# A change to a kernel

A Trainium2 kernel in raw Bass. Each change is traced through the code before it is run; then its result is given, and at the end why.

## The inputs

From the reference program:

~~~python
kernel_name = 'mk_adj_ffn_d1_adj_r2_70d53b'
~~~

The reference program's inputs, by name, type and shape:

~~~text
x: float32 [16, 512, 128]
adj: float32 [16, 512, 512]
L0_gnn_w_se: float32 [3, 128]
L0_gnn_b_se: float32 [3]
L0_gnn_conv1_w: float32 [128, 128, 1]
L0_gnn_bn1_g: float32 [128]
L0_gnn_bn1_b: float32 [128]
L0_gnn_bn1_m: float32 [128]
L0_gnn_bn1_v: float32 [128]
L0_gnn_conv2_w: float32 [128, 128, 17]
L0_gnn_bn2_g: float32 [128]
L0_gnn_bn2_b: float32 [128]
L0_gnn_bn2_m: float32 [128]
L0_gnn_bn2_v: float32 [128]
L0_gnn_w_msg: float32 [128, 128]
L0_gnn_b_msg: float32 [128]
L0_gnn_w_ih: float32 [384, 256]
L0_gnn_b_ih: float32 [384]
L0_gnn_w_hh: float32 [384, 128]
L0_gnn_b_hh: float32 [384]
L0_ffn_gamma: float32 [128]
L0_ffn_beta: float32 [128]
L0_ffn_Wr: float32 [128, 8]
L0_ffn_br: float32 [8]
L0_ffn_W1: float32 [8, 128, 256]
L0_ffn_b1: float32 [8, 256]
L0_ffn_W2: float32 [8, 256, 128]
L0_ffn_b2: float32 [8, 128]
~~~

## The kernel

This version passes the check below. Parts that the changes do not touch are left out, as marked.

~~~python
from contextlib import ExitStack
import numpy as np
import concourse.bass as bass
from concourse import mybir
F32 = mybir.dt.float32
F32R = mybir.dt.float32r
U32 = mybir.dt.uint32
I32 = mybir.dt.int32
ALU = mybir.AluOpType
ACT = mybir.ActivationFunctionType
AX = mybir.AxisListType
P = 128
GRAPHS = 16
NODES = 512
NT = NODES // P
TOKENS = GRAPHS * NODES
TAPS = 17
# ... lines 18 to 20 left out
EXPERTS = 8
HALVES = 2
TOP = 2
EPS = 1e-5
# ... lines 25 to 37 stand in the diff
R_W = P
R_ID = P + EXPERTS
DUMMY = EXPERTS * REGION
# ... lines 41 to 44 left out
TAPS_B = TAPS // 2
IH = CONV_B + TAPS_B
HH = IH + 6
# ... lines 48 to 53 left out
HALF = NODES // 2
# ... lines 55 to 63 left out
C_IOTA = C_DV + 1
C_HALF = C_IOTA + EXPERTS + 1
# ... lines 66 to 68 left out
C_STEP = C_TID + NT
C_TRI8 = C_STEP + LAST
C_OH = C_TRI8 + EXPERTS * EXPERTS
CCOLS = C_OH + EXPERTS * EXPERTS
W1COLS = 4 * P
X_B1 = 2 * P
# ... lines 75 to 80 stand in the diff
DENSE_STEPS = 9
AT_SUM, AT_NORM, AT_ROUTE = 1, 6, 9
TAB_STEPS = 16
LAST_STEPS = 15
# ... lines 85 to 107 left out
def gnn_moe(nc, x, adj_t, weights, vectors, consts, pads, routed, w1_all, w2_all, out):
    x_v = x.rearrange("g (t p) d -> g p t d", p=P)
    adj_v = adj_t.rearrange("g (t p) n -> g p t n", p=P)
    out_v = out[0:TOKENS, :].rearrange("(g t p) d -> g p t d", p=P, t=NT)
    with ExitStack() as ctx:
        def sb(name, shape, dt=F32):
            return ctx.enter_context(nc.sbuf_tensor(name, shape, dt))
        def bank(name):
            return ctx.enter_context(nc.psum_tensor(name, [P, 512], F32))
        def sem(name):
            return ctx.enter_context(nc.semaphore(name))
# ... lines 119 to 129 left out
        w2_t = [sb(f"w2_t{i}", [P, XCOLS]) for i in range(RING)]
# ... lines 131 to 146 left out
        cst = sb("cst", [P, CCOLS])
# ... lines 148 to 151 left out
        x_ln = sb("x_ln", [P, NT, P])
# ... lines 153 to 155 left out
        mv = sb("mv", [P, 2, NT, 2])
# ... lines 157 to 162 stand in the diff
        xlT_h = sb("xlT_h", [P, NODES], F32R)
        xlT_l = sb("xlT_l", [P, NODES], F32R)
# ... lines 165 to 178 left out
        both = tz[:, 0:HALF]
# ... lines 180 to 182 left out
        xc = nn
# ... lines 184 to 186 left out
        row = sb("row", [P, NT, ROW])
# ... lines 188 to 201 left out
        at_u = sb("at_u", [P, NT * 2], U32)
        t_c = sb("t_c", [1, EXPERTS], I32)
        t_q = sb("t_q", [1, EXPERTS], I32)
        t_a = sb("t_a", [1, EXPERTS])
        t_d = sb("t_d", [1, EXPERTS])
        t_tri = sb("t_tri", [1, EXPERTS, EXPERTS])
        t_cum = sb("t_cum", [1, EXPERTS])
        t_z = sb("t_z", [1, EXPERTS + 1])
        t_le = sb("t_le", [1, LAST, EXPERTS])
        t_e = sb("t_e", [1, LAST])
        t_oh = sb("t_oh", [1, LAST, EXPERTS + 1])
        t_s = sb("t_s", [1, LAST])
        t_mc = sb("t_mc", [1, EXPERTS + 1])
        t_tk = sb("t_tk", [1, EXPERTS])
# ... lines 216 to 218 left out
        parts = {
            "first": (SE, 3, w_raw[:, (TAPS + TAPS_B) * P:(TAPS + TAPS_B + 3) * P]),
            "conv_s": (CONV_S, TAPS_B, w_raw[:, TAPS * P:(TAPS + TAPS_B) * P]),
            "conv_a": (CONV_A, TAPS_A, w_raw[:, 0:TAPS_A * P]),
            "conv_b": (CONV_B, TAPS_B, w_raw[:, TAPS_A * P:TAPS * P]),
            "gates": (IH, 9, gates_raw[:]),
        }
        G0, G1, G2, H0, H1, Y, C2, M = (bank(n) for n in ("G0", "G1", "G2", "H0", "H1", "Y", "C2", "M"))
# ... lines 227 to 229 left out
        w_loaded, w_hi_done, w_lo_done = (
            {name: sem(f"{what}_{name}") for name in parts} for what in ("w_loaded", "w_hi", "w_lo"))
        vec_loaded, cst_loaded = sem("vec_loaded"), sem("cst_loaded")
        conv_summed = sem("conv_summed")
        zeroed, rows_set = sem("zeroed"), sem("rows_set")
# ... lines 235 to 239 left out
        x_ln_loaded, x_res_loaded, adj_loaded, out_set, rows_out = map(
            sem, ("x_ln_loaded", "x_res_loaded", "adj_loaded", "out_set", "rows_out"))
# ... lines 242 to 246 left out
        xnT_f32, xlT_f32, h1_f32, s_f32, msg_f32, msg_done, gap_tanh, uv_hi, exp_done = map(
            sem, ("xnT_f32", "xlT_f32", "h1_f32", "s_f32", "msg_f32", "msg_done", "gap_tanh", "uv_hi", "exp_done"))
        both_f32, xc_hi, nmp_hi, r_tanh, z_tanh, gh_f32, n_tanh = map(
            sem, ("both_f32", "xc_hi", "nmp_hi", "r_tanh", "z_tanh", "gh_f32", "n_tanh"))
        ln1_step, xl_ready, ln2_step, nb_done, xn_ready, x1_ready, rstd = map(
            sem, ("ln1_step", "xl_ready", "ln2_step", "nb_done", "xn_ready", "x1_ready", "rstd"))
        xlT_hi, xlT_split, odd_hi, odd_split = map(sem, ("xlT_hi", "xlT_split", "odd_hi", "odd_split"))
        rt_step, uv_split, a_prod, xc_pre, xc_split = map(
# ... lines 255 to 260 stand in the diff
        xt_in = [sem(f"xt_in{i}") for i in range(RING)]
        w1_in = [sem(f"w1_in{i}") for i in range(RING)]
        w2_in = [sem(f"w2_in{i}") for i in range(RING)]
        pe_xtT, xT_hi, xT_split, pe_h, gelu_done, pe_y, yT_done, pe_yT, own_step, own_done, y_done, added = map(
# ... lines 265 to 270 left out
        def is_graph(g, n):
# ... lines 272 to 282 stand in the diff
            return ROUTER_STEPS * min(d, ROUTED) + DENSE_STEPS * max(0, d - ROUTED)
# ... lines 284 to 295 left out
        def bank_set(m):
            return 0 if m < STREAMED else m % 2
        def is_tile(item):
# ... lines 299 to 307 stand in the diff
            def load(name):
                first, blocks, raw = parts[name]
# ... lines 310 to 312 left out
            sp.dma_start(cst[:], consts).then_inc(cst_loaded, 16)
            for name in ("first", "conv_a", "conv_b"):
# ... lines 315 to 320 stand in the diff
            sp.dma_start(routed[DUMMY:DUMMY + SLOTS * TILE, :], pads).then_inc(pads_stored, 16)
            sp.dma_start(out[TOKENS:TOKENS + TILE, :], pads[0:TILE, 0:P]).then_inc(out_set, 16)
            def tile_loads(j, at, e):
                sp.dma_start(xt[j][:], routed[bass.ds(at, TILE), :].rearrange("(t p) c -> p t c", p=P)).then_inc(
                    xt_in[j], 16)
                sp.dma_start(w1_t[j][:].bitcast(F32), w1_all[bass.ds(e, 1), :, :].rearrange("e p h -> p (e h)")).then_inc(
                    w1_in[j], 16)
                sp.dma_start(w2_t[j][:], w2_all[bass.ds(e, 1), :, :].rearrange("e p h -> p (e h)")).then_inc(w2_in[j], 16)
            def choice(table, i):
                at = sp.value_load(t_start[table][0:1, i:i + 1], min_val=0, max_val=DUMMY + (SLOTS - 1) * TILE)
                e = sp.value_load(t_expert[table][0:1, i:i + 1], min_val=0, max_val=EXPERTS - 1)
                return at, e
            def dense_loads(k):
                if k >= 2:
                    sp.wait_ge(pe_y, last_of_load(k - 2) + 1)
                    sp.wait_ge(yT_done, last_of_load(k - 2) + 1)
# ... lines 337 to 349 stand in the diff
                    sp.dma_start(w2_all.rearrange("e p h -> p e h"), w2_s[:]).then_inc(w12_stored, 16)
                if tail:
# ... lines 352 to 356 left out
                    sp.dma_start(adj[:], adj_v[g + 1]).then_inc(adj_loaded, 16)
# ... lines 358 to 380 stand in the diff
            sp.wait_ge(rows_out, 16 * NT * TOP * ROUTED)
            sp.wait_ge(pads_stored, 16 * (EXPERTS + 1))
            def last_loads(n):
# ... lines 384 to 397 stand in the diff
            sp.wait_ge(out_set, 16 * (GRAPHS + 1))
            sp.wait_ge(added, 16 * TT * (STREAMED + LAST))
        @block.tensor
        def _(pe):
            ident = cst[:, C_ID:C_ID + P]
            def product(psum, w, rhs_h, rhs_l, start=True, stop=True):
                pe.matmul(psum, hi(w), rhs_h, start=start, stop=False)
                pe.matmul(psum, hi(w), rhs_l, start=False, stop=False)
                return pe.matmul(psum, lo(w), rhs_h, start=False, stop=stop)
# ... lines 407 to 421 left out
            def conv_diff(a, b):
                for k in range(a, b):
                    h, i = divmod(k, TAPS_A)
                    last = product(C2[:, h * HALF:(h + 1) * HALF], CONV_A + k, cv_h[:, h, i:i + HALF],
                                   cv_l[:, h, i:i + HALF], start=(i == 0), stop=(k in (TAPS_A - 1, TAPS - 1)))
                if b == TAPS:
                    last.then_inc(pe_conv2, 1)
            def dist(j):
                pe.matmul(DIST[j][:], u_s[:, j * P:(j + 1) * P], v_s[:], start=True, stop=True).then_inc(pe_dist, 1)
            def turn(n, j, loads, s=0, free=1):
                pe.wait_ge(xt_in[j], loads)
                if n > 0:
                    pe.wait_ge(xT_split, n + 1 - free)
                row_transposes(XT[s], xt[j], TT).then_inc(pe_xtT, 1)
# ... lines 436 to 442 left out
            def hidden(n, j, loads, m=None):
                m = n if m is None else m
                pe.wait_ge(xT_split, n + 1)
                pe.wait_ge(w1_in[j], loads)
                if m > 0:
                    pe.wait_ge(gelu_done, m if m <= STREAMED else m - 1)
                hidden_products(HID[bank_set(m)], w1_t[j], xT_h[n % 2][:], xT_l[n % 2][:])
# ... lines 450 to 463 left out
            def back(m):
                pe.wait_ge(yT_done, m + 1)
                for t in range(TT):
                    last = pe.transpose(YO[bank_set(m)][:, TILE + t * P:TILE + (t + 1) * P],
                                        yT[m % 2][:, t * P:(t + 1) * P], ident)
                last.then_inc(pe_yT, 1)
            def first(g):
                pe.wait_ge(xlT_split, g + 1)
                if not is_graph(g, 0):
                    pe.wait_ge(nmp_split, g)
                product(G0[:], CONV1, xlT_h[:], xlT_l[:]).then_inc(pe_conv1, 1)
            def head(g):
                if not is_graph(g, 0):
                    pe.wait_ge(r_tanh, g)
                product(G2[:], SE, xlT_h[:], xlT_l[:]).then_inc(pe_s, 1)
# ... lines 479 to 497 stand in the diff
# ... lines 498 to 501 left out
                if is_graph(g, 0):
                    pe.wait_ge(w_lo_done["conv_s"], 1)
                    pe.wait_ge(w_lo_done["conv_a"], 1)
                pe.wait_ge(odd_split, g + 1)
                conv_sum(0, 5)
                if tail:
                    pe.wait_ge(gru_step, 3 * d + 3)
# ... lines 509 to 529 left out
# ... lines 530 to 551 stand in the diff
                tile_a(2)
                if tail:
# ... lines 554 to 575 left out
                product(G2[:], IH + 3, nm_h, nm_l, start=False).then_inc(pe_r, 1)
                product(G1[:], IH + 4, nm_h, nm_l, start=False).then_inc(pe_z, 1)
# ... lines 578 to 587 stand in the diff
                    head(g + 1)
                tile_b(3)
# ... lines 590 to 632 left out
        def _(act):
            def w_hi_part(name):
                first, blocks, raw = parts[name]
                if name == "conv_s":
                    act.wait_ge(conv_summed, 1)
                else:
                    act.wait_ge(w_loaded[name], 16)
                nc.scalar.copy(w_hi[:, first * P:(first + blocks) * P], raw).then_inc(w_hi_done[name], 1)
            def turned(n, s=0, before=None):
                act.wait_ge(pe_xtT, n + 1)
                if n >= 2:
                    act.wait_ge(pe_h, n - 1 if before is None else before + 1)
                nc.scalar.copy(xT_h[n % 2][:], XT[s][:, 0:TILE]).then_inc(xT_hi, 1)
# ... lines 646 to 675 left out
            def first(g):
                act.wait_ge(pe_conv1, g + 1)
                if not is_graph(g, 0):
# ... lines 679 to 697 stand in the diff
                nc.scalar.activation(s_f[0:64, :], G2[0:64, :], ACT.Identity, bias=vec[0:64, V_SE:V_SE + 1])
                nc.scalar.activation(s_f[64:P, :], G2[64:P, :], ACT.Square,
# ... lines 700 to 708 left out
                nc.scalar.activation(msg_f, G1[:], ACT.Relu, bias=vec[:, V_BM:V_BM + 1]).then_inc(msg_f32, 1)
                act.wait_ge(xlT_split, g + 1)
# ... lines 711 to 716 stand in the diff
                nc.scalar.activation(both, C2[:, 0:HALF], ACT.Identity, scale=dv[:, D_SC2:D_SC2 + 1],
                                     bias=dv[:, D_BI2:D_BI2 + 1]).then_inc(both_f32, 1)
# ... lines 719 to 724 left out
                if is_graph(g, 0):
# ... lines 726 to 739 stand in the diff
                if more:
# ... lines 741 to 760 left out
# ... lines 761 to 769 stand in the diff
            run(iteration)
            d = GRAPHS - 1
# ... lines 772 to 797 left out
        def _(pool):
            def w_lo_part(name):
                first, blocks, raw = parts[name]
                cols = slice(first * P, (first + blocks) * P)
                pool.wait_ge(w_hi_done[name], 1)
                nc.gpsimd.tensor_tensor(w_lo[:, cols], raw, w_hi[:, cols].bitcast(F32),
                                        ALU.subtract).then_inc(w_lo_done[name], 1)
            def add(n, m=None):
# ... lines 806 to 809 left out
                for t in range(TT):
                    nc.gpsimd.indirect_dma_start(
# ... lines 812 to 853 stand in the diff
            pool.wait_ge(cst_loaded, 16)
            pool.wait_ge(dv_step, 1)
# ... lines 856 to 866 stand in the diff
            add(STREAMED - 1)
            pool.wait_ge(out_set, 16 * (ROUTED + 1))
# ... lines 869 to 877 stand in the diff
                first, blocks, raw = parts[name]
                cols = slice(first * P, (first + blocks) * P)
                dve.wait_ge(w_hi_done[name], 1)
                nc.vector.tensor_tensor(w_lo[:, cols], raw, w_hi[:, cols].bitcast(F32),
                                        ALU.subtract).then_inc(w_lo_done[name], 1)
# ... lines 883 to 890 left out
            def over(ap, axis, shape):
                return ap.unsqueeze(axis).broadcast_to(shape)
            def carry_wait():
                nc.vector.memset(spare[:], 0.0)
            def statistics(src, which, step, g, scale, bias):
# ... lines 896 to 903 left out
# ... lines 904 to 914 stand in the diff
                last.then_inc(xl_ready, 1)
            def split_lo(graph):
                dve.wait_ge(xlT_hi, graph + 1)
                nc.vector.tensor_tensor(xlT_l[:], M[:], xlT_h[:].bitcast(F32), ALU.subtract).then_inc(xlT_split, 1)
            def router_steps(d):
                done = [0]
                def step(instruction, wait=True):
                    done[0] += 1
                    instruction.then_inc(rt_step, 1)
                    if wait:
                        dve.wait_ge(rt_step, router_first(d) + done[0])
# ... lines 926 to 961 left out
                def place():
# ... lines 963 to 980 left out
                    step(nc.vector.tensor_copy(at_u[:], at_f[:].rearrange("p t k -> p (t k)")), wait=False)
                    assert done[0] == ROUTER_STEPS
# ... lines 983 to 1000 stand in the diff
                    s_e1 = [1, tiles, EXPERTS + 1]
                    steps = cst[0:1, C_STEP:C_STEP + tiles]
# ... lines 1003 to 1031 stand in the diff
            def table_of(d):
                return table_steps(d, LAST, 2) if d == ROUTED - 1 else table_steps(d, SLOTS, d % 2)
# ... lines 1034 to 1038 left out
            def tile_lo(n, s=0):
                dve.wait_ge(xT_hi, n + 1)
                nc.vector.tensor_tensor(xT_l[n % 2][:], XT[s][:, 0:TILE], xT_h[n % 2][:].bitcast(F32),
                                        ALU.subtract).then_inc(xT_split, 1)
# ... lines 1043 to 1075 left out
            def residual_sum(d, out_t):
# ... lines 1077 to 1082 left out
                nc.vector.scalar_tensor_tensor(out=flat(x1_of(d)), in0=out_t[:], scalar=0.5, in1=flat(x_res), op0=ALU.mult,
# ... lines 1084 to 1091 stand in the diff
                dve.wait_ge(h1_f32, g + 1)
                split(h1[:, 1:PADDED:2], cv_h[:, 2, :], cv_l[:, 2, :], odd_hi, odd_split, g)
            def differences(g):
                nc.vector.tensor_tensor(diff[:, 0, :], h1[:, 0:PADDED:2], h1[:, 1:PADDED:2], ALU.subtract)
                nc.vector.tensor_tensor(diff[:, 1, :], h1[:, 2:PADDED + 2:2], h1[:, 1:PADDED:2],
# ... lines 1097 to 1108 stand in the diff
                    nc.vector.scalar_tensor_tensor(
# ... lines 1110 to 1119 left out
                    nc.vector.tensor_copy(w2_s[:, :, X_OH:X_OH + EXPERTS],
# ... lines 1121 to 1133 stand in the diff
                operands_lo(g)
# ... lines 1135 to 1156 stand in the diff
                if more:
# ... lines 1158 to 1169 left out
                nc.vector.tensor_tensor(nm_l, G0[:], nm_h.bitcast(F32), ALU.subtract).then_inc(nmp_split, 1)
                tile_split(3)
# ... lines 1172 to 1178 stand in the diff
                nc.vector.scalar_tensor_tensor(out=tr[:], in0=tr[:], scalar=1.0, in1=gh[:], op0=ALU.add,
                                               op1=ALU.mult).then_inc(gate_step, 1)
                dve.wait_ge(z_tanh, g + 1)
                if tail:
# ... lines 1183 to 1188 stand in the diff
                tile_split(4)
# ... lines 1190 to 1192 left out
                nc.vector.scalar_tensor_tensor(out=tz[:], in0=tz[:], scalar=-1.0, in1=nn[:], op0=ALU.add,
# ... lines 1194 to 1201 stand in the diff
            nc.vector.memset(u_s[96:P, :].bitcast(F32), -0.5)
# ... lines 1203 to 1224 left out
            nc.vector.tensor_tensor(dv[:, D_BI1:D_BI2 + 1], vec[:, V_B1:V_B2 + 1], dv[:, D_BI1:D_BI2 + 1],
                                    ALU.subtract).then_inc(dv_step, 1)
            dve.wait_ge(cst_loaded, 16)
# ... lines 1228 to 1236 stand in the diff
            nc.vector.tensor_copy(pre[:, NT, :], cst[:, C_START:C_START + EXPERTS])
            dve.wait_ge(pe_br, 1)
# ... lines 1239 to 1248 stand in the diff
            sums = {}
            for i in range(-2, len(items) + 1):
                if i + 2 < len(items) and is_tile(items[i + 2]):
                    m, n, j, loads = items[i + 2]
                    tile_lo(n, bank_set(m))
                    own_weight(n, j, loads)
                if i >= 1:
# ... lines 1256 to 1258 left out
                    else:
                        half = (item[1], item[3])
                        dense_weigh(*item, sums.get(half))
                        sums[half] = item[0]
# ... lines 1263 to 1269 stand in the diff
                    choose(M[:, 0:NT * EXPERTS])
# ... lines 1271 to 1281 left out
    for row in S_ROWS:
# ... lines 1283 to 1306 left out
    for row in S_ROWS:
# ... lines 1308 to 1325 left out
    routed = nc.dram_tensor("routed", (DUMMY + SLOTS * TILE, ROW), F32, kind="Internal").ap()
# ... lines 1327 to 1332 left out
~~~

## The check

Each version is built for the chip and then run in the instruction-level simulator with its race detector on. The run must end, and the outputs must be finite and agree with the reference within bounds. A version can fail by a data race, a semaphore race, a deadlock, NaN or inf, wrong values, a read of memory that it has not written, or a refusal by the build. The simulator fills memory that was never written with NaN and refuses most reads of bytes that still belong to an earlier tile.

## Change 1, to the kernel above

~~~diff
--- before.py
+++ after.py
@@ -25,13 +25,15 @@
 TILE = 256
 TT = TILE // P
 SLOTS = 4
+FIRST = 4
 RING = 2 * SLOTS
 DENSE = 2
 ROUTED = GRAPHS - DENSE
 TILES = ROUTED * NODES * TOP // TILE + EXPERTS - 1
 LAST = TILES - (SLOTS * (ROUTED - 1) - (EXPERTS - 1))
-STREAMED = SLOTS * (ROUTED - 1)
-SPACED = 2
+STREAMED = SLOTS * (GRAPHS - FIRST)
+SPACED = 4
+ADD_ITEMS = 3
 TAKEN = SLOTS * TILE
 REGION = TOKENS + 4 * P
 ROW = 144
@@ -75,6 +77,8 @@
 X_B2 = X_B1 + HALVES
 X_OH = X_B2 + 1
 XCOLS = 272
+ROOT_STEPS = 3
+ROOT_MAGIC = 0x5F3759DF
 ROUTER_GAP = 3
 ROUTER_PRE = 12
 ROUTER_STEPS = 20
@@ -157,6 +161,8 @@
         ve = sb("ve", [P, 2 * NT])
         spare = sb("spare", [P, 2])
         rs = sb("rs", [P, 2 * NT])
+        rt_h = sb("rt_h", [P, 2 * NT])
+        rt_t = sb("rt_t", [P, 2 * NT])
         nb = sb("nb", [P, NT])
         xl = sb("xl", [P, NT, P])
         xlT = sb("xlT", [P, NODES])
@@ -255,6 +261,7 @@
             sem, ("rt_step", "uv_split", "a_prod", "xc_pre", "xc_split"))
         diff_f32, diff_hi, diff_split = map(sem, ("diff_f32", "diff_hi", "diff_split"))
         nmp_split, gate_step, gru_step, xc_base = map(sem, ("nmp_split", "gate_step", "gru_step", "xc_base"))
+        root_step = sem("root_step")
         tab_step, xd_hi, xd_split = map(sem, ("tab_step", "xd_hi", "xd_split"))
         wd1_in = [sem(f"wd1_in{i}") for i in range(2)]
         wd2_in = [sem(f"wd2_in{i}") for i in range(2)]
@@ -272,11 +279,9 @@
             return isinstance(g, int) and g == n
         def flat(tile):
             return tile[:, :, :].rearrange("p t d -> p (t d)")
-        def tile_of(at, j):
-            g, pair, odd = at
-            if j == SLOTS:
-                return SLOTS * (g - 2), SLOTS * odd, 16 * pair
-            return SLOTS * (g - 3) + j, SLOTS * (1 - odd) + j, 16 * (pair if odd else pair - 1)
+        def tile_of(g, j):
+            n = SLOTS * (g - FIRST) + j
+            return n, n % RING, 16 * (n // RING + 1)
         def x1_of(d):
             return x1 if d < ROUTED else x1_d[d - ROUTED]
         def router_first(d):
@@ -299,9 +304,13 @@
             return len(item) == 4
         def last_of_load(k):
             return max(item[0] for item in items if not is_tile(item) and item[4] == k)
+        def loads_in_order():
+            at = [(last_of_load(k - 2), 1, k) for k in range(2, DENSE * EXPERTS)]
+            at += [(STREAMED + ADD_ITEMS * (n - RING - STREAMED + 1), 0, n) for n in range(STREAMED, STREAMED + LAST)]
+            return [entry[1:] for entry in sorted(at)]
         def run(iteration):
             for g in range(GRAPHS):
-                iteration((g, g // 2, g % 2), tail=g > 0, more=g < GRAPHS - 1, moe=g > 2)
+                iteration(g, tail=g > 0, more=g < GRAPHS - 1, moe=g >= FIRST)
         block = ctx.enter_context(nc.Block())
         @block.sync
         def _(sp):
@@ -315,6 +324,8 @@
                 load(name)
             sp.dma_start(adj[:], adj_v[0]).then_inc(adj_loaded, 16)
             load("gates")
+            sp.wait_ge(xl_ready, 1)
+            sp.dma_start(x_ln[:], x_v[1]).then_inc(x_ln_loaded, 16)
             sp.dma_start(w1_raw[:], weights[:, W1 * P:(W1 + 16) * P]).then_inc(w1_loaded, 16)
             sp.dma_start(w2_s[:, :, 0:2 * P],
                          weights[:, W2 * P:(W2 + 16) * P].rearrange("p (e h) -> p e h", e=EXPERTS)).then_inc(w2_loaded, 16)
@@ -337,13 +348,13 @@
                 e = k % EXPERTS
                 sp.dma_start(wd1[k % 2][:].bitcast(F32), w1_all[e, :, :]).then_inc(wd1_in[k % 2], 16)
                 sp.dma_start(wd2[k % 2][:], w2_all[e, :, :]).then_inc(wd2_in[k % 2], 16)
-            def iteration(at, tail, more, moe):
-                g, pair, odd = at
+            def iteration(g, tail, more, moe):
                 d = g - 1
-                def slot(j):
-                    if g >= 4:
-                        sp.wait_ge(added, 16 * TT * (SLOTS * (g - 4) + j + 1))
-                    tile_loads(SLOTS * odd + j, *chosen[j])
+                def next_loads(j):
+                    n, slot, loads = tile_of(g + 1, j)
+                    if n >= RING:
+                        sp.wait_ge(added, 16 * TT * (n - RING + 1))
+                    tile_loads(slot, *chosen[j])
                 if g == 1:
                     sp.wait_ge(w12_ready, 2)
                     sp.dma_start(w1_all.rearrange("e p h -> p e h"), w1_s[:].bitcast(F32)).then_inc(w12_stored, 16)
@@ -358,23 +369,21 @@
                 if g < GRAPHS - 2:
                     sp.wait_ge(xl_ready, g + 2)
                     sp.dma_start(x_ln[:], x_v[g + 2]).then_inc(x_ln_loaded, 16)
-                if 2 <= g <= ROUTED:
-                    sp.wait_ge(tab_step, TAB_STEPS * (g - 1))
+                if FIRST - 1 <= g < GRAPHS - 1:
+                    sp.wait_ge(tab_step, TAB_STEPS * (g - 2))
                 sp.dma_start(x_res[:], x_v[g]).then_inc(x_res_loaded, 16)
-                if g == 2:
+                if g == FIRST - 1:
                     sp.wait_ge(w12_stored, 32)
                     sp.wait_ge(pads_stored, 16)
-                if 2 <= g <= ROUTED:
-                    chosen = [choice(odd, j) for j in range(SLOTS)]
+                if FIRST - 1 <= g < GRAPHS - 1:
+                    chosen = [choice(g % 2, j) for j in range(SLOTS)]
                     sp.wait_ge(rows_out, 16 * NT * TOP * (g - 1))
                     for j in range(SLOTS):
-                        slot(j)
-            sp.wait_ge(xl_ready, 1)
-            sp.dma_start(x_ln[:], x_v[1]).then_inc(x_ln_loaded, 16)
+                        next_loads(j)
             run(iteration)
             for k in range(2):
                 dense_loads(k)
-            sp.wait_ge(tab_step, TAB_STEPS * (ROUTED - 1) + LAST_STEPS)
+            sp.wait_ge(tab_step, TAB_STEPS * (ROUTED - 2) + LAST_STEPS)
             for e in range(EXPERTS):
                 at = sp.value_load(t_pad[0:1, e:e + 1], min_val=e * REGION, max_val=e * REGION + TOKENS)
                 sp.dma_start(routed[bass.ds(at, TILE), :], pads[0:TILE, :]).then_inc(pads_stored, 16)
@@ -384,14 +393,11 @@
                 at, e = choice(2, n - STREAMED)
                 sp.wait_ge(added, 16 * TT * (n - RING + 1))
                 tile_loads(n % RING, at, e)
-            n, k = STREAMED, 2
-            while n < STREAMED + LAST or k < DENSE * EXPERTS:
-                if n < STREAMED + LAST:
-                    last_loads(n)
-                    n += 1
-                if k < DENSE * EXPERTS and n >= STREAMED + 6:
-                    dense_loads(k)
-                    k += 1
+            for is_dense, i in loads_in_order():
+                if is_dense:
+                    dense_loads(i)
+                else:
+                    last_loads(i)
             for q in range(DENSE):
                 sp.wait_ge(y_done, last_of_load((q + 1) * EXPERTS - 1) + 1)
                 sp.dma_start(out_v[ROUTED + q], x1_d[q][:]).then_inc(out_set, 16)
@@ -479,19 +485,18 @@
                 if not is_graph(g, 0):
                     pe.wait_ge(z_tanh, g)
                 product(G1[:], MSG, xlT_h[:], xlT_l[:]).then_inc(pe_msg, 1)
-            def iteration(at, tail, more, moe):
-                g, pair, odd = at
+            def iteration(g, tail, more, moe):
                 d = g - 1
                 def tile_a(j):
                     if moe:
-                        hidden(*tile_of(at, j))
-                    if (moe and (j < SLOTS - 1 or more)) or (g == 2 and j == SLOTS - 1):
-                        turn(*tile_of(at, j + 1))
-                    if moe and not is_graph(tile_of(at, j)[0], 0):
-                        back(tile_of(at, j)[0] - 1)
+                        hidden(*tile_of(g, j))
+                    if (moe and (j < SLOTS - 1 or more)) or (g == FIRST - 1 and j == SLOTS - 1):
+                        turn(*tile_of(g, j + 1))
+                    if moe and not is_graph(tile_of(g, j)[0], 0):
+                        back(tile_of(g, j)[0] - 1)
                 def tile_b(j):
                     if moe:
-                        second(tile_of(at, j)[0], w2_t[tile_of(at, j)[1]])
+                        second(tile_of(g, j)[0], w2_t[tile_of(g, j)[1]])
                 if is_graph(g, 1):
                     pe.wait_ge(w1_loaded, 16)
                     for n in range(16):
@@ -530,22 +535,21 @@
                 pe.wait_ge(msg_done, g + 1)
                 dist(3)
                 tile_a(1)
-                conv_diff(4, 10)
+                conv_diff(4, 14)
+                tile_b(1)
+                conv_diff(14, TAPS)
                 if tail:
                     pe.wait_ge(xn_ready, d + 1)
                     pe.wait_ge(exp_done, NT * g + 3)
                     row_transposes(G0, row, NT).then_inc(pe_xnT, 1)
-                conv_diff(10, 14)
-                tile_b(1)
-                conv_diff(14, TAPS)
                 if is_graph(g, 0):
                     pe.wait_ge(w_lo_done["gates"], 1)
                 pe.wait_ge(exp_done, NT * g + NT)
+                product(G1[:], HH + 1, xlT_h[:], xlT_l[:], stop=False)
+                product(G2[:], HH, xlT_h[:], xlT_l[:], stop=False)
                 if tail:
                     pe.wait_ge(xnT_f32, d + 1)
                 product(G0[:], HH + 2, xlT_h[:], xlT_l[:]).then_inc(pe_hn, 1)
-                product(G1[:], HH + 1, xlT_h[:], xlT_l[:], stop=False)
-                product(G2[:], HH, xlT_h[:], xlT_l[:], stop=False)
                 if more:
                     pe.wait_ge(xl_ready, g + 2)
                     transposes(M, flat(xl)).then_inc(pe_xT, 1)
@@ -578,10 +582,10 @@
                 if more:
                     first(g + 1)
                 tile_a(3)
-                if tail and d < ROUTED:
-                    pe.wait_ge(tab_step, TAB_STEPS * d + 1)
-                elif tail:
-                    pe.wait_ge(rt_step, router_first(d) + 1)
+                if tail and 0 < d < ROUTED:
+                    pe.wait_ge(tab_step, TAB_STEPS * (d - 1) + 1)
+                if tail:
+                    pe.wait_ge(rt_step, router_first(d) + (ROUTER_STEPS - 2 if d < ROUTED else 1))
                 product(C2[:], IH + 2, xc_h[:], xc_l[:], stop=False)
                 product(C2[:], IH + 5, nm_h, nm_l, start=False).then_inc(pe_n, 1)
                 if more:
@@ -679,19 +683,18 @@
                     act.wait_ge(diff_split, g)
                 nc.scalar.activation(h1[:, PAD:PAD + NODES], G0[:], ACT.Relu, scale=dv[:, D_SC1:D_SC1 + 1],
                                      bias=dv[:, D_BI1:D_BI1 + 1]).then_inc(h1_f32, 1)
-            def iteration(at, tail, more, moe):
-                g, pair, odd = at
+            def iteration(g, tail, more, moe):
                 d = g - 1
                 def tile_turned(j):
-                    if (moe and (j < SLOTS or more)) or (g == 2 and j == SLOTS):
-                        turned(tile_of(at, j)[0])
+                    if (moe and (j < SLOTS or more)) or (g == FIRST - 1 and j == SLOTS):
+                        turned(tile_of(g, j)[0])
                 def tile_gelu(j):
                     if moe:
-                        n, slot, loads = tile_of(at, j)
+                        n, slot, loads = tile_of(g, j)
                         act.wait_ge(w2_in[slot], loads)
                         gelu(n, w2_t[slot])
                 def tile_results(j):
-                    n = tile_of(at, 0)[0] + j
+                    n = tile_of(g, 0)[0] + j
                     if moe and n >= 0:
                         results(n, w2_t[n % RING])
                 act.wait_ge(pe_s, g + 1)
@@ -711,6 +714,8 @@
                 if tail:
                     act.wait_ge(gru_step, 3 * d + 1)
                 nc.scalar.copy(xlT[:], M[:]).then_inc(xlT_f32, 1)
+                if is_graph(g, 0):
+                    w_hi_part("gates")
                 act.wait_ge(pe_conv_s, g + 1)
                 if tail:
                     act.wait_ge(gru_step, 3 * d + 3)
@@ -726,14 +731,14 @@
                     act.wait_ge(w1_loaded, 16)
                     nc.scalar.activation(w1_s[:, :, 0:2 * P], w1_raw[:].rearrange("p (e h) -> p e h", e=EXPERTS),
                                          ACT.Copy, scale=vec[:, V_GAMMA:V_GAMMA + 1]).then_inc(w1_hi, 1)
-                if tail:
-                    normalized_rows(d)
                 tile_gelu(1)
                 tile_turned(2)
                 if tail:
+                    normalized_rows(d)
+                tile_results(1)
+                if tail:
                     act.wait_ge(pe_xnT, d + 1)
                     nc.scalar.copy(xnT[:], G0[:]).then_inc(xnT_f32, 1)
-                tile_results(1)
                 act.wait_ge(pe_hn, g + 1)
                 nc.scalar.activation(gh[:], G0[:], ACT.Identity, scale=0.5,
                                      bias=dv[:, D_N:D_N + 1]).then_inc(gh_f32, 1)
@@ -761,9 +766,10 @@
                 act.wait_ge(gate_step, 2 * g + 2)
                 nc.scalar.activation(nn[:], tr[:], ACT.Tanh, bias=vec[:, V_IH + 2:V_IH + 3]).then_inc(n_tanh, 1)
             w_hi_part("first")
+            w_hi_part("conv_a")
             turned_hi(0)
-            for name in ("conv_s", "conv_a", "conv_b", "gates"):
-                w_hi_part(name)
+            w_hi_part("conv_s")
+            w_hi_part("conv_b")
             act.wait_ge(vec_loaded, 16)
             act.wait_ge(dv_step, 6)
             first(0)
@@ -812,42 +818,28 @@
                         out=out, out_offset=bass.IndirectOffsetOnAxis(
                             ap=xt[j][:, t, R_ID:R_ID + 1].bitcast(U32), axis=0),
                         in_=y_t[j][:, t, :], in_offset=None, compute_op=ALU.add).then_inc(added, 16)
-            def powers(a, b):
-                nc.gpsimd.tensor_tensor(rs[:, a:b], ve[:, a:b], cst[:, C_HALF:C_HALF + b - a], ALU.pow).then_inc(rstd, 1)
-            def iteration(at, tail, more, moe):
-                g, pair, odd = at
+            def iteration(g, tail, more, moe):
                 d = g - 1
                 def tile_add(j):
-                    n = tile_of(at, 0)[0] + j
+                    n = tile_of(g, 0)[0] + j
                     if moe and n >= 0:
                         add(n)
-                if more:
-                    pool.wait_ge(ln1_step, 3 * g + 6)
-                if tail:
-                    pool.wait_ge(ln2_step, 3 * d + 3)
-                powers(0 if tail else NT, 2 * NT if more else NT)
+                def rows_to_experts(a, b):
+                    for n in range(a * TOP, b * TOP):
+                        nc.gpsimd.indirect_dma_start(
+                            out=routed, out_offset=bass.IndirectOffsetOnAxis(ap=at_u[:, n:n + 1], axis=0),
+                            in_=row[:, n // TOP, :], in_offset=None).then_inc(rows_out, 16)
                 if moe:
                     pool.wait_ge(out_set, 16 * (g - 1))
                 tile_add(-1)
-                pool.wait_ge(both_f32, g + 1)
-                pool.wait_ge(xlT_f32, g + 1)
-                if tail:
-                    pool.wait_ge(gru_step, 3 * d + 3)
-                pairs = "p (m h) -> p m h"
-                nc.gpsimd.tensor_tensor(xc[:].rearrange(pairs, h=2), xlT[:].rearrange(pairs, h=2),
-                                        both.unsqueeze(2).broadcast_to([P, HALF, 2]),
-                                        ALU.add).then_inc(xc_base, 1)
                 tile_add(0)
                 tile_add(1)
                 if tail and d < ROUTED:
                     pool.wait_ge(rt_step, router_first(d) + ROUTER_STEPS)
-                    for t in range(NT):
-                        for k in range(TOP):
-                            n = t * TOP + k
-                            nc.gpsimd.indirect_dma_start(
-                                out=routed, out_offset=bass.IndirectOffsetOnAxis(ap=at_u[:, n:n + 1], axis=0),
-                                in_=row[:, t, :], in_offset=None).then_inc(rows_out, 16)
+                    rows_to_experts(0, NT // 2)
                 tile_add(2)
+                if tail and d < ROUTED:
+                    rows_to_experts(NT // 2, NT)
             nc.gpsimd.memset(row[:], 0.0).then_inc(zeroed, 1)
             nc.gpsimd.memset(h1[:, 0:PAD], 0.0)
             nc.gpsimd.memset(h1[:, PAD + NODES:], 0.0).then_inc(zeroed, 1)
@@ -856,11 +848,7 @@
             nc.gpsimd.tensor_tensor(dv[:, D_P1:D_P2 + 1], dv[:, D_P1:D_P2 + 1], cst[:, C_HALF:C_HALF + 2],
                                     ALU.pow).then_inc(dv_pow, 1)
             pool.wait_ge(ln1_step, 3)
-            powers(NT, 2 * NT)
-            pool.wait_ge(w_loaded["conv_a"], 16)
-            pool.wait_ge(w_loaded["conv_b"], 16)
-            nc.gpsimd.tensor_tensor(parts["conv_s"][2], parts["conv_a"][2][:, 0:TAPS_B * P], parts["conv_b"][2],
-                                    ALU.add).then_inc(conv_summed, 1)
+            nc.gpsimd.tensor_tensor(rs[:, NT:2 * NT], ve[:, NT:2 * NT], cst[:, C_HALF:C_HALF + NT], ALU.pow).then_inc(rstd, 1)
             w_lo_part("conv_b")
             w_lo_part("gates")
             run(iteration)
@@ -869,9 +857,6 @@
             for item in items:
                 if is_tile(item):
                     add(item[1], item[0])
-                if item[0] == STREAMED:
-                    pool.wait_ge(ln2_step, 3 * GRAPHS)
-                    powers(0, NT)
         @block.vector
         def _(dve):
             def w_lo_part(name):
@@ -904,11 +889,39 @@
                 dve.wait_ge(step, 3 * g + 2)
                 nc.vector.tensor_scalar(ve[:, which * NT:(which + 1) * NT], mv[:, which, :, 1], scale, bias, ALU.mult,
                                         ALU.add).then_inc(step, 1)
+            def roots(g, a, b):
+                first = (2 + 3 * ROOT_STEPS) * g
+                root, square, half = rs[:, a:b], rt_t[:, a:b], rt_h[:, a:b]
+                if a == 0:
+                    dve.wait_ge(ln2_step, 3 * g)
+                if b > NT:
+                    dve.wait_ge(ln1_step, 3 * g + 6)
+                nc.vector.tensor_scalar(root.bitcast(I32), ve[:, a:b].bitcast(I32), -0.5, float(ROOT_MAGIC), ALU.mult,
+                                        ALU.add).then_inc(root_step, 1)
+                nc.vector.tensor_scalar(half, ve[:, a:b], -0.5, None, ALU.mult).then_inc(root_step, 1)
+                for i in range(ROOT_STEPS):
+                    done = first + 2 + 3 * i
+                    yield
+                    dve.wait_ge(root_step, done)
+                    nc.vector.tensor_tensor(square, root, root, ALU.mult).then_inc(root_step, 1)
+                    yield
+                    dve.wait_ge(root_step, done + 1)
+                    nc.vector.tensor_tensor(square, square, half, ALU.mult).then_inc(root_step, 1)
+                    yield
+                    dve.wait_ge(root_step, done + 2)
+                    nc.vector.scalar_tensor_tensor(out=root, in0=square, scalar=1.5, in1=root, op0=ALU.add,
+                                                   op1=ALU.mult).then_inc(root_step, 1)
+                yield
+                dve.wait_ge(root_step, first + 2 + 3 * ROOT_STEPS)
+            def all_roots(g, a, b):
+                for _ in roots(g, a, b):
+                    pass
             def statistics_x(graph):
                 dve.wait_ge(x_ln_loaded, 16 * graph + 16)
                 statistics(x_ln, 1, ln1_step, graph, 1.0, EPS)
             def normalize_x(graph):
-                dve.wait_ge(rstd, graph + 1)
+                if graph == 0:
+                    dve.wait_ge(rstd, 1)
                 for t in range(NT):
                     last = nc.vector.tensor_scalar(xl[:, t, :], x_ln[:, t, :], mv[:, 1, t, 0:1],
                                                    rs[:, NT + t:NT + t + 1], ALU.subtract, ALU.mult)
@@ -983,18 +996,20 @@
                 return choose, place
             def table_steps(d, tiles, table):
                 start, expert = t_start[table], t_expert[table]
-                first = TAB_STEPS * d
+                first = TAB_STEPS * (d - 1)
                 done = [0]
                 every = tiles == LAST
-                def step(instruction, wait=True):
+                def step(instruction, wait=True, beside=None):
                     done[0] += 1
                     instruction.then_inc(tab_step, 1)
                     if wait:
+                        if beside:
+                            next(beside, None)
                         dve.wait_ge(tab_step, first + done[0])
                 def count():
                     step(nc.vector.tensor_scalar(t_c[:], COUNTS[0:1, :], float(TILE - 1) if every else 0.0, None,
                                                  ALU.add), wait=False)
-                def tables():
+                def tables(beside):
                     done[0] = 1
                     dve.wait_ge(tab_step, first + 1)
                     s_e = [1, tiles, EXPERTS]
@@ -1003,29 +1018,29 @@
                     oh, ends = t_oh[:, 0:tiles, :], t_le[:, 0:tiles, :]
                     if every:
                         step(nc.vector.tensor_scalar(t_pad[:], t_c[:], -float(TILE - 1), None, ALU.add), wait=False)
-                    step(nc.vector.tensor_scalar(t_q[:], t_c[:], -TILE, None, ALU.bitwise_and))
-                    step(nc.vector.tensor_tensor(t_a[:], t_q[:], t_d[:], ALU.subtract))
+                    step(nc.vector.tensor_scalar(t_q[:], t_c[:], -TILE, None, ALU.bitwise_and), beside=beside)
+                    step(nc.vector.tensor_tensor(t_a[:], t_q[:], t_d[:], ALU.subtract), beside=beside)
                     step(nc.vector.tensor_tensor(t_tri[:], cst[0:1, C_TRI8:C_TRI8 + 64].rearrange(
-                        "p (e f) -> p e f", f=EXPERTS), over(t_a[:], 1, [1, EXPERTS, EXPERTS]), ALU.mult))
-                    step(nc.vector.tensor_reduce(t_cum[:], t_tri[:], AX.X, ALU.add))
+                        "p (e f) -> p e f", f=EXPERTS), over(t_a[:], 1, [1, EXPERTS, EXPERTS]), ALU.mult), beside=beside)
+                    step(nc.vector.tensor_reduce(t_cum[:], t_tri[:], AX.X, ALU.add), beside=beside)
                     step(nc.vector.tensor_tensor(t_z[:, 0:EXPERTS], t_q[:], t_cum[:], ALU.subtract), wait=False)
-                    step(nc.vector.tensor_tensor(ends, over(t_cum[:], 1, s_e), over(steps, 2, s_e), ALU.is_le))
-                    step(nc.vector.tensor_reduce(t_e[:, 0:tiles], ends, AX.X, ALU.add))
+                    step(nc.vector.tensor_tensor(ends, over(t_cum[:], 1, s_e), over(steps, 2, s_e), ALU.is_le), beside=beside)
+                    step(nc.vector.tensor_reduce(t_e[:, 0:tiles], ends, AX.X, ALU.add), beside=beside)
                     step(nc.vector.tensor_scalar(expert[:], t_e[:, 0:tiles], float(EXPERTS - 1), None,
                                                  ALU.min), wait=False)
                     step(nc.vector.tensor_tensor(oh, over(cst[0:1, C_IOTA:C_IOTA + EXPERTS + 1], 1, s_e1),
-                                                 over(t_e[:, 0:tiles], 2, s_e1), ALU.is_equal))
-                    step(nc.vector.tensor_tensor(oh, oh, over(t_z[:], 1, s_e1), ALU.mult))
-                    step(nc.vector.tensor_reduce(t_s[:, 0:tiles], oh, AX.X, ALU.add))
+                                                 over(t_e[:, 0:tiles], 2, s_e1), ALU.is_equal), beside=beside)
+                    step(nc.vector.tensor_tensor(oh, oh, over(t_z[:], 1, s_e1), ALU.mult), beside=beside)
+                    step(nc.vector.tensor_reduce(t_s[:, 0:tiles], oh, AX.X, ALU.add), beside=beside)
                     if every:
-                        step(nc.vector.tensor_tensor(t_s[:, 0:tiles], t_s[:, 0:tiles], steps, ALU.add))
+                        step(nc.vector.tensor_tensor(t_s[:, 0:tiles], t_s[:, 0:tiles], steps, ALU.add), beside=beside)
                         step(nc.vector.tensor_scalar(start[:], t_s[:, 0:tiles], float(DUMMY), None, ALU.min),
                              wait=False)
                         assert done[0] == LAST_STEPS
                         return
                     step(nc.vector.tensor_tensor(start[:], t_s[:, 0:tiles], steps, ALU.add), wait=False)
-                    step(nc.vector.tensor_scalar(t_mc[:, 1:], t_cum[:], float(TAKEN), None, ALU.min))
-                    step(nc.vector.tensor_tensor(t_tk[:], t_mc[:, 1:], t_mc[:, 0:EXPERTS], ALU.subtract))
+                    step(nc.vector.tensor_scalar(t_mc[:, 1:], t_cum[:], float(TAKEN), None, ALU.min), beside=beside)
+                    step(nc.vector.tensor_tensor(t_tk[:], t_mc[:, 1:], t_mc[:, 0:EXPERTS], ALU.subtract), beside=beside)
                     step(nc.vector.tensor_tensor(t_d[:], t_d[:], t_tk[:], ALU.add), wait=False)
                     assert done[0] == TAB_STEPS
                 return count, tables
@@ -1084,8 +1099,7 @@
                                                op1=ALU.add).then_inc(x1_ready, 1)
                 dve.wait_ge(x1_ready, d + 1)
                 statistics(x1_of(d), 0, ln2_step, d, 1.0 + EPS, EPS * EPS)
-            def shift(d, powers_done):
-                dve.wait_ge(rstd, powers_done)
+            def shift(d):
                 nc.vector.scalar_tensor_tensor(out=nb[:], in0=mv[:, 0, :, 0], scalar=-1.0, in1=rs[:, 0:NT],
                                                op0=ALU.mult, op1=ALU.mult).then_inc(nb_done, 1)
             def first(g):
@@ -1097,12 +1111,11 @@
                                     ALU.subtract).then_inc(diff_f32, 1)
                 dve.wait_ge(diff_f32, g + 1)
                 split(diff[:], cv_h[:, 0:2, :], cv_l[:, 0:2, :], diff_hi, diff_split, g)
-            def iteration(at, tail, more, moe):
-                g, pair, odd = at
+            def iteration(g, tail, more, moe):
                 d = g - 1
                 if tail:
                     choose, place = router_steps(d)
-                    if d < ROUTED:
+                    if 0 < d < ROUTED:
                         count = table_of(d)[0]
                 if is_graph(g, 1):
                     dve.wait_ge(w1_hi, 1)
@@ -1121,13 +1134,13 @@
                                           cst[:, C_OH:C_OH + 64].rearrange("p (e f) -> p e f", f=EXPERTS))
                     nc.vector.memset(w2_s[:, :, X_OH + EXPERTS:], 0.0).then_inc(w12_ready, 1)
                 def tile_split(j):
-                    if (moe and (j < SLOTS or more)) or (g == 2 and j == SLOTS):
-                        tile_lo(tile_of(at, j)[0])
+                    if (moe and (j < SLOTS or more)) or (g == FIRST - 1 and j == SLOTS):
+                        tile_lo(tile_of(g, j)[0])
                 def tile_own(j):
                     if moe:
-                        own_weight(*tile_of(at, j))
+                        own_weight(*tile_of(g, j))
                 def tile_weigh(j):
-                    n = tile_of(at, 0)[0] + j
+                    n = tile_of(g, 0)[0] + j
                     if moe and n >= 0:
                         weigh(n)
                 tile_split(1)
@@ -1135,22 +1148,33 @@
                 if tail:
                     residual_sum(d, G0)
                 tile_own(0)
-                if tail:
-                    shift(d, g + 2)
+                if 1 < d <= ROUTED:
+                    of_rows = roots(g, 0, 2 * NT if more else NT)
+                    table_of(d - 1)[1](of_rows)
+                    for _ in of_rows:
+                        pass
+                else:
+                    all_roots(g, 0 if tail else NT, 2 * NT if more else NT)
+                if tail:
+                    shift(d)
+                tile_weigh(0)
                 if more:
                     normalize_x(g + 1)
                 dve.wait_ge(adj_loaded, 16 * g + 16)
                 for j in range(NT):
                     dve.wait_ge(exp_done, NT * g + j + 1)
                     nc.vector.tensor_tensor(ex[:, j, :], ex[:, j, :], adj[:, j, :], ALU.mult).then_inc(a_prod, 1)
-                tile_weigh(0)
-                if 0 < d <= ROUTED:
-                    table_of(d - 1)[1]()
                 tile_split(2)
                 tile_own(1)
+                dve.wait_ge(both_f32, g + 1)
+                dve.wait_ge(xlT_f32, g + 1)
+                if tail:
+                    dve.wait_ge(gru_step, 3 * d + 3)
+                pairs = xc[:].rearrange("p (m h) -> p m h", h=2)
+                nc.vector.tensor_tensor(pairs, xlT[:].rearrange("p (m h) -> p m h", h=2),
+                                        both.unsqueeze(2).broadcast_to([P, HALF, 2]), ALU.add).then_inc(xc_base, 1)
                 dve.wait_ge(pe_conv2, g + 1)
                 dve.wait_ge(xc_base, g + 1)
-                pairs = xc[:].rearrange("p (m h) -> p m h", h=2)
                 nc.vector.scalar_tensor_tensor(out=pairs, in0=C2[:].rearrange("p (h m) -> p m h", h=2),
                                                scalar=dv[:, D_SC2:D_SC2 + 1], in1=pairs, op0=ALU.mult,
                                                op1=ALU.add).then_inc(xc_pre, 1)
@@ -1172,7 +1196,7 @@
                 tile_own(2)
                 if tail:
                     place()
-                    if d < ROUTED:
+                    if 0 < d < ROUTED:
                         count()
                 dve.wait_ge(r_tanh, g + 1)
                 dve.wait_ge(gh_f32, g + 1)
@@ -1183,6 +1207,8 @@
                     dve.wait_ge(pe_outT, d + 1)
                 nc.vector.scalar_tensor_tensor(out=gr[:], in0=tz[:], scalar=1.0, in1=xlT[:], op0=ALU.add,
                                                op1=ALU.mult).then_inc(gru_step, 1)
+                if more:
+                    first(g + 1)
                 dve.wait_ge(pe_n, g + 1)
                 dve.wait_ge(gate_step, 2 * g + 1)
                 nc.vector.tensor_tensor(tr[:], tr[:], C2[:], ALU.add).then_inc(gate_step, 1)
@@ -1194,8 +1220,6 @@
                                                op1=ALU.mult).then_inc(gru_step, 1)
                 dve.wait_ge(gru_step, 3 * g + 2)
                 nc.vector.tensor_tensor(gr[:], gr[:], tz[:], ALU.subtract).then_inc(gru_step, 1)
-                if more:
-                    first(g + 1)
                 tile_weigh(3)
                 if more:
                     differences(g + 1)
@@ -1228,9 +1252,18 @@
             statistics_x(0)
             normalize_x(0)
             w_lo_part("first")
+            dve.wait_ge(w_loaded["conv_a"], 16)
+            dve.wait_ge(w_loaded["conv_b"], 16)
+            nc.vector.tensor_tensor(parts["conv_s"][2], parts["conv_a"][2][:, 0:TAPS_B * P], parts["conv_b"][2],
+                                    ALU.add).then_inc(conv_summed, 1)
             split_lo(0)
+            w_lo_part("conv_a")
+            dve.wait_ge(conv_summed, 1)
             w_lo_part("conv_s")
-            w_lo_part("conv_a")
+            dve.wait_ge(zeroed, 2)
+            first(0)
+            differences(0)
+            statistics_x(1)
             nc.vector.tensor_copy(tri_r[:], cst[:, C_TRI:C_TRI + P])
             nc.vector.tensor_copy(tid[:], cst[:, C_TID:C_TID + NT])
             nc.vector.tensor_copy(t_d[:], cst[0:1, C_BASE:C_BASE + EXPERTS])
@@ -1239,10 +1272,6 @@
             nc.vector.tensor_tensor(br_b[:], H0[:, 16:16 + EXPERTS], vec[:, V_BR:V_BR + EXPERTS],
                                     ALU.add).then_inc(br_set, 1)
             dve.wait_ge(br_set, 1)
-            dve.wait_ge(zeroed, 2)
-            first(0)
-            differences(0)
-            statistics_x(1)
             run(iteration)
             d = GRAPHS - 1
             choose, place = router_steps(d)
@@ -1263,7 +1292,8 @@
                 if i == AT_SUM + 1:
                     residual_sum(d, M)
                 if i == AT_SUM + 2:
-                    shift(d, GRAPHS + 2)
+                    all_roots(GRAPHS, 0, NT)
+                    shift(d)
                 if i == AT_NORM + 1:
                     dense_split(DENSE - 1)
                 if i == AT_ROUTE + 1:
~~~

### Trace

1. The diff, in order.
- Constants: `FIRST = 4`, `STREAMED = SLOTS * (GRAPHS - FIRST)`, `SPACED`, `ADD_ITEMS`, root constants; `rt_h`, `rt_t` (32 B each per partition) and `root_step`.
- `tile_of(g, j)`, `loads_in_order`, integer `g` passed to every `iteration`, `moe=g >= FIRST`.
- SP: earlier `x_ln` load of graph 1; streaming starts at g=3; tail loads sorted.
- PE: `conv_diff`, `row_transposes(G0…)` and the G1/G2 products reordered; waits before C2 changed.
- ACT: `gates` split moved into graph 0; `normalized_rows` later.
- Pool: `powers`, the conv sum and the `xc_base` add leave; row scatters split in halves.
- DVE: Newton roots, tables interleaved with them, `xc_base` add, `first(g+1)` earlier, new prologue order.

2. Does LAST=18 still cover the tail? TILES = 14·512·2/256 + 7 = 63. STREAMED falls from 52 to 48, which looks four short. Tables now run for d'=1..13, of which 12 are streamed. At table d' the rows of d'+1 graphs are counted, so at least 4(d'+1)−7 full tiles exist. Taking four per table, the total after 12 tables is at least min(48, 4(j+1)−7+4(12−j)) = 45. The rest is at most 63−45 = 18. The extra graph of delay supplies the four.

3. `tab_step`. `if 0 < d < ROUTED: count()` gives d=1..13, and `first = TAB_STEPS * (d - 1)` starts at 0. `if 1 < d <= ROUTED: … table_of(d - 1)[1](of_rows)` completes d'=1 at g=3, d'=12 at g=14, and d'=13 (LAST form) at g=15. SP at g=3 waits 16·1; at g=14 it waits 16·12; in the tail, `TAB_STEPS * (ROUTED - 2) + LAST_STEPS` = 207. The increments are 12·16+15 = 207. Parity: the table is d'%2 = (g−2)%2, and `choice(g % 2, j)` agrees.
Can the table at g overwrite one that SP still reads? SP's choices at g−2 precede its `x_res` load at g−1, while DVE's `residual_sum(d)`, which consumes that load, precedes the table at g. That position is safe as far as the printed order shows; the exact wait is left out.

4. Tile indices. g=4: n=0..3, slots 0..3, loads 16. g=5: slots 4..7. g=6: n=8, slot 0, loads 32. g=15: n=44..47, slots 4..7, loads 96. At g=3 `turn(*tile_of(3,4))` is n=0; ACT and DVE have the same `g == FIRST - 1 and j == SLOTS`. SP at g issues `tile_of(g + 1, j)` after `rows_out` 128·(g−1), thus graphs 0..g−2, which are those of table d'=g−2. For g=5, n=8 waits `added` for one tile, n−8=0, added by Pool in iteration 4. For j=3, n=11 needs tile 3, which is `tile_add(-1)` in iteration 5, before that iteration's scatters. Pool's `out_set` 16·(g−1) covers the pad and graphs 0..g−3, exactly the graphs of the tiles it adds.

5. Is the root legal and right? `root.bitcast(I32)` = −0.5·bits + magic: VectorE computes in FP32 internally and converts integers, so low bits are lost, and only the seed suffers. The result stays below 2^31. Then `half` = −0.5·ve, `square` = y², square·half, (square+1.5)·y: the Newton step. Three passes bring a seed error of a few percent to fp32 level. Eleven increments per call; g=0 ends at 11, g=15 starts at 165 and ends at 176, `all_roots(GRAPHS, 0, NT)` starts at 176. Inside, done = first+2, +5, +8, and the final wait is first+11. The Trainium skill's VectorE page says that a same-engine read-after-write is not safe without a wait; each dependent operand here has one.
Interleaving: `of_rows` yields ten times; normal tables call `next` eleven times, LAST ten times, and the trailing loop drains it. Both sequences keep their own waits, on different buffers. `ln2_step` 3g and `ln1_step` 3g+6 match the statistics counts.

6. Who waited on `rstd`? `normalize_x` now waits only for graph 0, which Pool still increments once; later reads follow the last `root_step` wait. `shift` reads `rs` after the same wait. ACT's `normalized_rows` has its wait left out; `nb_done` comes after the roots, so a wait on it suffices.

7. Prologue cycle? DVE: `w_lo_part("first")`, conv sum, `split_lo(0)`, conv_a, conv_s, `first(0)`. ACT: first, conv_a, `turned_hi(0)`, conv_s (after `conv_summed`), conv_b, `first(0)`. DVE issues the sum before waiting for `xlT_hi`, and ACT's conv_s waits for nothing later. `dve.wait_ge(zeroed, 2)` rests on Pool memsets issued first. Pool then stops on `w_hi_done["gates"]` until ACT's graph 0; PE needs gates only near `product(G1[:], HH + 1…)`, after the exps. SP loads gates before `sp.wait_ge(xl_ready, 1)`, and normalization of graph 0 does not need `w1_raw`. The `br_b` read of H0 is later than before, yet still before DVE's `operands_lo(0)`, which feeds `uv_split` and dist.

8. Does `first(g+1)` before `pe_n` lock DVE and ACT? It needs `h1_f32` g+2. ACT's `n_tanh` needs `gate_step` 2g+2, which DVE now gives later. ACT's iteration ends with `n_tanh`, and its `if more:` part stands above it, so its `first(g+1)` comes first; PE's `first(g+1)` stands before `tile_a(3)` and the C2 products. No cycle. cv plane 2 is overwritten only after PE's current graph has passed `pe_conv2`.

9. `xc_base` on DVE: `both` and `xlT` are guarded by `both_f32`, `xlT_f32` and `gru_step` 3d+3, and the next reader by `xc_base` g+1. All operands are SBUF. Earlier `tile_weigh(0)`: the needed `back` is in PE's `tile_a(1)`, whose `xT_split` came from `tile_split(1)`, and the printed PE waits before it do not include `a_prod` or the new `xl_ready`.

10. PE banks. G1/G2 products now precede `xnT_f32`, but `exp_done` NT·g+NT still precedes them and ACT reads msg and s before its exps. G0 keeps its `xnT_f32` wait. `tile_gelu(1)` and `tile_turned(2)` use matmuls issued in `tile_a(1)`, so moving `normalized_rows` after them makes no cycle; `tile_results(1)` needs `tile_b(1)`, now issued before the transposes.
C2: for d≥1 the `tab_step` count read is waited for. For d=0 only router step 18 of 20 is; step 20 copies SBUF `at_f`. Step 19 is left out, so its operands cannot be read.

11. `loads_in_order`: tile 56 has key 48+3=51, tile 65 has 78; dense loads are keyed by the item they wait for. Ties put tiles first. Whether every third item is a tile depends on the left-out item list with `SPACED = 4`; a wrong spacing could block SP's queue. Eighteen tiles among about 50 items fits a spacing of three.

12. Weighing. Counts, parity, capacity and root arithmetic agree. The open places are step 19's read, the item list, and the `normalized_rows` wait, none showing a fault. The riskiest new access is the read of `rs` in `normalize_x` and `shift`, closed by `dve.wait_ge(root_step, first + 2 + 3 * ROOT_STEPS)`. The forecast is a pass, with a tail-load deadlock as the main remaining risk.

Verdict before the run: it passes the check (chance of passing: 77 in 100).

### Result

The version failed with a data race.

~~~text
PsumBankConflict: PSUM bank conflict (core 0): PE WRITE(C2) and the earlier DVE READ(C2) both use PSUM bank 6, partitions 0-31, and nothing orders them: the earlier instruction is DVE instruction #96 and engine PE is only synchronized with DVE instructions through #95.
Prior Instruction I-10141 : DVE TensorTensor wait:S[gate_step]>=1 out=[dt.float32@tr_set:[[512, 128], [1, 512]]] in=[dt.float32@tr_set:[[512, 128], [1, 512]], dt.float32@C2_set:[[512, 128], [1, 512]]] op=AluOpType.add  update:S[gate_step]++1
Current Instruction I-2809 :  PE Matmult wait:S[odd_split]>=2 out=[dt.float32@C2_set:[[512, 128], [1, 256]]] in=[dt.float32r@cv_h_set+528:[[792, 128], [1, 256]], dt.float32r@w_hi_set+3712:[[4736, 128], [1, 128]]] start_tensor_calc=True stop_tensor_calc=False tile_size=(128, 128) tile_position=(0, 0) 
~~~

## Trying a fix

The message sets PE's write of C2 after `odd_split` >= 2, which is `conv_sum(0, 5)` of graph 1, against DVE #96 waiting for `gate_step` >= 1: graph 0's `tr[:] + C2[:]`. PE knows DVE only through #95. The change moved `first(g + 1)`, whose split gives `odd_split` g+2, from behind that read to just before it. PE's `odd_split` wait therefore no longer covers the read, and its `gru_step` 3d+3 wait stands only after `conv_sum(0, 5)`. It is enough for PE to wait for the read's own increment or that of a later DVE compute instruction. DVE gives `gate_step` twice per graph, so graph d's read ends at 2d+2 = 2g. Waiting for that before `conv_sum(0, 5)` keeps the earlier `first(g + 1)`. The other printed overwrites of `xlT` and `both` keep their `gru_step` waits.

~~~diff
--- before.py
+++ after.py
@@ -509,4 +509,6 @@
                     pe.wait_ge(w_lo_done["conv_a"], 1)
                 pe.wait_ge(odd_split, g + 1)
+                if tail:
+                    pe.wait_ge(gate_step, 2 * d + 2)
                 conv_sum(0, 5)
                 if tail:
~~~

The wait counts exactly the C2 read, in every graph after the first. That read needs `pe_n` d+1, issued in PE's previous iteration, and the new wait adds no cycle; the next `gate_step` increment needs PE's later r products, so the count is not raced. No space is added. What remains is a hidden fault: graph 0's C2 products now rest on router step 18, and the last tile order is untested. A pass is likelier than not. Chance of passing: 83 in 100.

The patched version passed the check.

The run confirms that `gate_step` 2d+2 orders graph d's C2 read before the next graph's `conv_sum(0, 5)`, and the check found no second fault; the patched version was not run on a chip. The C2 products that the try called graph 0's are graph 1's, issued in iteration 1; they wait for step 18 of graph 0's router. The patch cures the fault. It gives up only the overlap of those matmuls with the add, which the shared bank forbids, and the earlier `first(g + 1)` stays. The printed code shows no other place to mend.

## Why change 1 failed

The deciding rule, from the message and the Trainium skill's PSUM page, is that accesses by two engines to one bank and quadrant need ordering.

In the passing kernel `first(g + 1)` followed `dve.wait_ge(gru_step, 3 * g + 2)`. That update lay behind `n_tanh`, and ACT's tanh waits for `gate_step` 2g+2, so the add had completed before the split posted.

On a chip. A collision raises an error and corrupts data, and an early matmul overwrites values not yet read.

The trace in hindsight. Step 8 went wrong. It asked of the moved `first(g+1)` only whether it makes a cycle and whether cv plane 2 is overwritten early; it never asked what `odd_split` had also guaranteed to PE by standing after the C2 add. Step 10, headed as the bank check, took C2 only for the reads by the count and the router's steps and left out the n-gate read against the next graph's first convolution.

The printed code sufficed to raise the question, though the body of `conv_sum` and a few PE lines before its call are left out. ACT fills `both` from `C2[:, 0:HALF]` after its `pe_conv_s` wait, which points to the convolution's bank.

Step 12's list of open places, "none showing a fault", omitted this one. Its main remaining risk, a tail-load deadlock, did not occur in the run of the patched version. The counts in steps 2 to 5 recount correctly.

To carry over. When a block that posts a semaphore moves earlier on its engine, list each access it formerly followed, and check that every other engine waiting on that semaphore is still ordered after those accesses before it makes a conflicting one: overwriting or reading the same data, or any access to the same PSUM bank and quadrant.
